# A change to a kernel

A Trainium2 kernel in raw Bass. Each change is traced through the code before it is run; then its result is given, and at the end why.

## The inputs

From the reference program:

~~~python
kernel_name = 'mk_gnn_resnorm_d1_gnn_r64_8cc6f9'
~~~

The reference program's inputs, by name, type and shape:

~~~text
x: float32 [100000, 128]
src: int32 [50000]
dst: int32 [50000]
edge_attr_20: float32 [50000, 20]
edge_weight: float32 [50000]
L0_gnn_W_in2f: float32 [128, 128]
L0_gnn_W_f1: float32 [20, 128]
L0_gnn_b_f1: float32 [128]
L0_gnn_W_f2: float32 [128, 128]
L0_gnn_b_f2: float32 [128]
L0_gnn_W_o1: float32 [128, 128]
L0_gnn_b_o1: float32 [128]
L0_gnn_W_o2: float32 [128, 128]
L0_gnn_b_o2: float32 [128]
~~~

## The kernel

This version passes the check below.

~~~python
import concourse.bass as bass
from concourse import mybir
from contextlib import ExitStack
def gnn_resnorm_kernel(nc, x, dstT, src, srcT, attrT, weightT, W_in2f, W_f1, b_f1, W_f2, b_f2,
                       W_o1, b_o1, W_o2, b_o2, out):
    f32, bf16, i32 = mybir.dt.float32, mybir.dt.bfloat16, mybir.dt.int32
    ALU = mybir.AluOpType
    ACT = mybir.ActivationFunctionType
    N, F = x.shape
    R, E = attrT.shape
    TE, NTILES = dstT.shape
    T = 4
    GE = T * TE
    NG = E // GE
    U = 4
    V = 6
    VS = 3
    NI = NG // U
    LEAD = 9
    NM = NI - LEAD
    assert NI * U == NG and NG * GE == E and NTILES * TE == E and F == 128
    MIX = ((0, (0, 1)), (1, (2,)), (2, (3, 4)), (3, (5,)))
    RING = (LEAD + 1) * U
    assert V % VS == 0 and V % 2 == 0 and 0 <= NG - NM * V <= U
    DUMP = GE
    CN = 12
    Q = CN // 4
    NCH = N // (128 * CN)
    NPP = NCH * CN
    ND = 128 * NPP
    TP, TN = 80, 2
    assert ND + TP * TN == N
    NS = 4
    KN = NCH // NS
    assert NCH == KN * NS + 1
    LOG2 = 0.6931471805599453
    EPS = 1e-5
    assert N + DUMP < (1 << 24)
    agg_dram = nc.dram_tensor("agg_dram", [N + DUMP, F], f32, kind="Internal").ap()
    ZN = 12
    NZ = (N + DUMP) // (128 * ZN)
    ZREST = N + DUMP - NZ * 128 * ZN
    assert ZREST % ZN == 0 and ZREST // ZN <= 128
    def chunked(a):
        return a[0:ND, :].rearrange("(p c) f -> p (c f)", c=NPP)
    def rest(a):
        return a[ND:N, :].rearrange("(p c) f -> p (c f)", c=TN)
    x_ch, agg_ch, out_ch = chunked(x), chunked(agg_dram), chunked(out)
    def wait(engine, semaphore, count):
        if not isinstance(count, int) or count > 0:
            engine.wait_ge(semaphore, count)
    def after(i, j):
        return (i, j + 1) if j + 1 < U else (i + 1, 0)
    ctx = ExitStack()
    with ctx:
        def sb(name, shape, dt=f32):
            return ctx.enter_context(nc.sbuf_tensor(name, shape, dt))
        def sem(name):
            return ctx.enter_context(nc.semaphore(name))
        w_in = sb("w_in", [F, F])
        w_f1 = sb("w_f1", [R, F])
        w_f2 = sb("w_f2", [F, F])
        w_o1 = sb("w_o1", [F, F])
        w_o2 = sb("w_o2", [F, F])
        bf1_col = sb("bf1_col", [F, 1])
        bo1_col = sb("bo1_col", [F, 1])
        b_rows = sb("b_rows", [1, 2, F])
        c_rows = sb("c_rows", [1, 2, F])
        c_parts = sb("c_parts", [1, 2, 3, F], bf16)
        c3 = sb("c3", [3, 2, T, F], bf16)
        ones3 = sb("ones3", [3, 128], bf16)
        neg_bf1, neg_bo1 = sb("neg_bf1", [F, 1]), sb("neg_bo1", [F, 1])
        left_f1, left_o1 = sb("left_f1", [F, 1]), sb("left_o1", [F, 1])
        ident = sb("ident", [128, 128])
        zeros = sb("zeros", [128, ZN * F])
        weight = sb("weight", [TE, NTILES])
        src_col = sb("src_col", [TE, NTILES], i32)
        src_f = sb("src_f", [TE, NTILES])
        dump_i = sb("dump_i", [TE, T], i32)
        dump = sb("dump", [TE, T])
        not_after = sb("not_after", [TE, GE])
        dst_idx = [sb(f"dst_idx{j}", [TE, T], i32) for j in range(U)]
        attr = [sb(f"attr{j}", [R, GE]) for j in range(U)]
        xg = [sb(f"xg{j}", [TE, T, F]) for j in range(U)]
        e1 = sb("e1", [F, GE])
        s1 = [sb(f"s1_{k}", [F, GE]) for k in range(2)]
        xt = [sb(f"xt{k}", [F, GE]) for k in range(2)]
        h = sb("h", [TE, T, F])
        msg = sb("msg", [128, RING * T * F])
        src_row = [sb(f"src_row{v}", [128, GE], i32) for v in range(VS)]
        SAME_AT = [TE * t * (t + 1) // 2 for t in range(T + 1)]
        same = [sb(f"same{k}", [TE, SAME_AT[T]]) for k in range(2)]
        rank = [sb(f"rank{k}", [TE, T]) for k in range(2)]
        dumped = sb("dumped", [TE, T])
        agg_idx = [sb(f"agg_idx{v}", [TE, T], i32) for v in range(VS)]
        sums = [sb(f"sums{v}", [TE, T, F]) for v in range(VS)]
        xn = [sb(f"xn{s}", [128, CN, F]) for s in range(NS)]
        an, rows_out = ([msg[:, n * CN * F:(n + 1) * CN * F].rearrange("p (c f) -> p c f", c=CN)
                         for n in range(a, a + NS)] for a in (0, NS))
        at = [sb(f"at{k}", [F, 512]) for k in range(2)]
        s2 = [sb(f"s2_{k}", [F, 512]) for k in range(2)]
        e2 = [sb(f"e2_{k}", [F, 512]) for k in range(2)]
        stats = sb("stats", [128, CN, 6])
        dmean = sb("dmean", [128, CN])
        msum = [sb(f"msum{k}", [128, CN]) for k in range(2)]
        m2 = sb("m2", [128, CN])
        var = [sb(f"var{k}", [128, CN]) for k in range(2)]
        rstd0 = [sb(f"rstd0_{k}", [128, CN]) for k in range(2)]
        newton = sb("newton", [128, CN])
        rstd = [sb(f"rstd{k}", [128, CN]) for k in range(2)]
        nmr = [sb(f"nmr{k}", [128, CN]) for k in range(2)]
        bank = [ctx.enter_context(nc.psum_tensor(f"bank{n}", [128, 512], f32)) for n in range(8)]
        z1_ps, xt_ps, h_ps, w_ps, sum_ps = bank[0:5]
        c_ps = bank[7]
        at_ps, z2_ps, y_ps = bank[0:2], bank[2:4], bank[4:6]
        weights_in = sem("weights_in")
        edges_in = sem("edges_in")
        c3_in = sem("c3_in")
        dst_in = [sem(f"dst_in{j}") for j in range(U)]
        src_in = [sem(f"src_in{v}") for v in range(VS)]
        attr_in = [sem(f"attr_in{j}") for j in range(U)]
        xg_in = [sem(f"xg_in{j}") for j in range(U)]
        zeroed = sem("zeroed")
        added = sem("added")
        xn_in = [sem(f"xn_in{s}") for s in range(NS)]
        an_in = [sem(f"an_in{s}") for s in range(NS)]
        out_done = [sem(f"out_done{s}") for s in range(NS)]
        zeros_set = sem("zeros_set")
        pool_consts = sem("pool_consts")
        dve_consts = sem("dve_consts")
        left_ready = sem("left_ready")
        split_step = sem("split_step")
        c_parts_ready = sem("c_parts_ready")
        gather_turns = sem("gather_turns")
        add_turns = sem("add_turns")
        z1_ready = sem("z1_ready")
        abs1_ready = sem("abs1_ready")
        e1_ready = sem("e1_ready")
        l1_ready = sem("l1_ready")
        s1_ready = sem("s1_ready")
        xtp_ready = sem("xtp_ready")
        xt_ready = sem("xt_ready")
        hp_ready = sem("hp_ready")
        h_ready = sem("h_ready")
        w_ready = sem("w_ready")
        msg_ready = sem("msg_ready")
        same_ready = sem("same_ready")
        dumped_ready = sem("dumped_ready")
        agg_idx_ready = sem("agg_idx_ready")
        sump_ready = sem("sump_ready")
        sums_ready = sem("sums_ready")
        atp_ready = sem("atp_ready")
        at_ready = sem("at_ready")
        z2_ready = sem("z2_ready")
        abs2_ready = sem("abs2_ready")
        e2_ready = sem("e2_ready")
        l2_ready = sem("l2_ready")
        s2_ready = sem("s2_ready")
        y_ready = sem("y_ready")
        xy_ready = sem("xy_ready")
        stat_step = sem("stat_step")
        var_ready = sem("var_ready")
        lnvar_ready = sem("lnvar_ready")
        rough_ready = sem("rough_ready")
        norm_step = sem("norm_step")
        rstd_ready = sem("rstd_ready")
        norm_ready = sem("norm_ready")
        rows_ready = sem("rows_ready")
        normalise_turns = sem("normalise_turns")
        N_WEIGHTS = 9
        def batch(k, s, q, back):
            n = Q * s + q - back
            turns = n // (Q * NS)
            n -= turns * Q * NS
            return NS * (k + turns) + n // Q, n // Q, n % Q, Q * NS * (k + turns) + n
        def b_slot(s, q):
            return (Q * s + q) % 2
        def real(*at_batch):
            return not isinstance(at_batch[3], int) or at_batch[3] >= 0
        def node_loop(engine, step):
            for s in range(NS):
                for q in range(Q):
                    step(0, s, q)
            with engine.Fori(1, KN) as k:
                for s in range(NS):
                    for q in range(Q):
                        step(k, s, q)
            for q in range(Q):
                step(KN, 0, q)
        LAST = (KN, 0, Q - 1)
        REST = Q * NCH
        RS, RB = 1, REST % 2
        block = ctx.enter_context(nc.Block())
        @block.sync
        def _(sp):
            for j in range(U):
                sp.dma_start(dst_idx[j][:, :], dstT[:, j * T:(j + 1) * T]).then_inc(dst_in[j], 16)
                sp.dma_start(attr[j][:, :], attrT[:, j * GE:(j + 1) * GE]).then_inc(attr_in[j], 16)
            for t, a in ((w_f1, W_f1), (w_in, W_in2f), (w_f2, W_f2), (w_o1, W_o1), (w_o2, W_o2)):
                sp.dma_start(t[:, :], a).then_inc(weights_in, 16)
            sp.dma_start(bf1_col[:, :], b_f1.rearrange("(p a) -> p a", a=1)).then_inc(weights_in, 16)
            sp.dma_start(bo1_col[:, :], b_o1.rearrange("(p a) -> p a", a=1)).then_inc(weights_in, 16)
            sp.dma_start(b_rows[:, 0, :], b_f2.rearrange("(a n) -> a n", a=1)).then_inc(weights_in, 16)
            sp.dma_start(b_rows[:, 1, :], b_o2.rearrange("(a n) -> a n", a=1)).then_inc(weights_in, 16)
            sp.dma_start(weight[:, :], weightT).then_inc(edges_in, 16)
            sp.dma_start(src_col[:, :], srcT).then_inc(edges_in, 16)
            for v in range(VS):
                sp.dma_start(src_row[v][:, :], src[v * GE:(v + 1) * GE].partition_broadcast(128)).then_inc(src_in[v], 16)
            sp.wait_ge(c_parts_ready, 1)
            for k in range(2):
                for t in range(T):
                    sp.dma_start(c3[:, k, t, :], c_parts[0:1, k, :, :]).then_inc(c3_in, 16)
            def next_front(i, j):
                sp.wait_ge(xg_in[j], 16 * T * (i + 1))
                sp.dma_start(dst_idx[j][:, :], dstT[:, bass.ds((i + 1) * U * T + j * T, T)]).then_inc(dst_in[j], 16)
                sp.wait_ge(z1_ready, U * i + j + 1)
                sp.dma_start(attr[j][:, :], attrT[:, bass.ds((i + 1) * U * GE + j * GE, GE)]).then_inc(attr_in[j], 16)
            def next_back(s, b):
                m = V * s + b
                sp.wait_ge(same_ready, m + 1)
                sp.dma_start(src_row[b % VS][:, :],
                             src[bass.ds((m + VS) * GE, GE)].partition_broadcast(128)).then_inc(src_in[b % VS], 16)
            zero_ch = agg_dram[0:NZ * 128 * ZN, :].rearrange("(p c) f -> p (c f)", p=128)
            sp.wait_ge(zeros_set, 1)
            sp.dma_start(agg_dram[NZ * 128 * ZN:N + DUMP, :].rearrange("(p c) f -> p (c f)", c=ZN),
                         zeros[0:ZREST // ZN, :]).then_inc(zeroed, 16)
            def zero(n):
                sp.dma_start(zero_ch[:, bass.ds(n * ZN * F, ZN * F)], zeros[:, :]).then_inc(zeroed, 16)
            for n in range(NZ % LEAD):
                zero(n)
            with sp.Fori(0, LEAD) as i:
                for j in range(U):
                    for n in range(j * (NZ // LEAD) // U, (j + 1) * (NZ // LEAD) // U):
                        zero(i * (NZ // LEAD) + NZ % LEAD + n)
                    next_front(i, j)
            with sp.Fori(0, NM - 1) as s:
                for j, backs in MIX:
                    next_front(LEAD + s, j)
                    for b in backs:
                        next_back(s, b)
            for b in range(NG - V * (NM - 1) - VS):
                next_back(NM - 1, b)
            def load_x(c, s):
                sp.dma_start(xn[s][:, :, :].rearrange("p c f -> p (c f)"),
                             x_ch[:, bass.ds(c * CN * F, CN * F)]).then_inc(xn_in[s], 16)
            def load_agg(c, s):
                sp.dma_start(an[s][:, :, :].rearrange("p c f -> p (c f)"),
                             agg_ch[:, bass.ds(c * CN * F, CN * F)]).then_inc(an_in[s], 16)
            def store(c, s):
                sp.dma_start(out_ch[:, bass.ds(c * CN * F, CN * F)],
                             rows_out[s][:, :, :].rearrange("p c f -> p (c f)")).then_inc(out_done[s], 16)
            def step(c, s):
                if not isinstance(c, int) or c >= 2:
                    sp.wait_ge(rows_ready, c - 1)
                    store(c - 2, (s - 2) % NS)
                    if not isinstance(c, int) or c + 2 < NCH:
                        load_x(c + 2, (s + 2) % NS)
                sp.wait_ge(atp_ready, Q * (c + 1))
                if not isinstance(c, int) or c + 4 < NCH:
                    load_agg(c + 4, s)
            for s in range(NS):
                load_x(s, s)
            sp.wait_ge(added, 16 * NTILES)
            for s in range(NS):
                load_agg(s, s)
            for s in range(NS):
                step(s, s)
            with sp.Fori(1, KN - 1) as k:
                for s in range(NS):
                    step(NS * k + s, s)
            for s in range(NS):
                step(NS * (KN - 1) + s, s)
                if s == RS:
                    sp.dma_start(an[RS][0:TP, 0:TN, :].rearrange("p c f -> p (c f)"), rest(agg_dram)).then_inc(an_in[RS], 16)
            step(NCH - 1, 0)
            sp.dma_start(xn[RS][0:TP, 0:TN, :].rearrange("p c f -> p (c f)"), rest(x)).then_inc(xn_in[RS], 16)
            sp.wait_ge(rows_ready, NCH - 1)
            store(NCH - 2, (NCH - 2) % NS)
            sp.wait_ge(rows_ready, NCH)
            store(NCH - 1, 0)
            sp.wait_ge(rows_ready, NCH + 1)
            sp.dma_start(rest(out), rows_out[RS][0:TP, 0:TN, :].rearrange("p c f -> p (c f)")).then_inc(out_done[RS], 16)
            for s in range(NS):
                sp.wait_ge(out_done[s], 16 * (KN + (s in (0, RS))))
        @block.gpsimd
        def _(pool):
            def gather(i, j, tiles):
                for t in tiles:
                    pool.indirect_dma_start(
                        out=xg[j][:, t, :], out_offset=None, in_=x,
                        in_offset=bass.IndirectOffsetOnAxis(ap=dst_idx[j][:, t:t + 1], axis=0),
                    ).then_inc(xg_in[j], 16)
            def ready_to_gather(i, j):
                pool.wait_ge(dst_in[j], 16 * (i + 1))
                wait(pool, xtp_ready, U * (i - 1) + j + 1)
                pool.sem_inc(gather_turns, 1)
            def add(s, b):
                m = V * s + b
                pool.wait_ge(agg_idx_ready, m + 1)
                pool.wait_ge(sums_ready, m + 1)
                wait(pool, added, 16 * T * m)
                pool.sem_inc(add_turns, 1)
                for t in range(T):
                    pool.indirect_dma_start(
                        out=agg_dram, in_=sums[b % VS][:, t, :], in_offset=None,
                        out_offset=bass.IndirectOffsetOnAxis(ap=agg_idx[b % VS][:, t:t + 1], axis=0),
                        compute_op=ALU.add,
                    ).then_inc(added, 16)
            nc.gpsimd.memset(ident[:, :], 0.0).then_inc(pool_consts, 1)
            nc.gpsimd.memset(not_after[:, :], 1.0).then_inc(pool_consts, 1)
            ready_to_gather(0, 0)
            gather(0, 0, range(T))
            pool.wait_ge(pool_consts, 2)
            pool.affine_select(out=ident[:, :], in_=ident[:, :], compare_op=ALU.not_equal, fill=1.0,
                               base=0, pattern=[[-1, 128]], channel_multiplier=1).then_inc(pool_consts, 1)
            pool.affine_select(out=not_after[:, :], in_=not_after[:, :], compare_op=ALU.is_ge, fill=0.0,
                               base=GE - TE, pattern=[[-1, GE]], channel_multiplier=1).then_inc(pool_consts, 1)
            pool.iota(dump_i[:, :], pattern=[[TE, T]], base=N, channel_multiplier=1).then_inc(pool_consts, 1)
            for j in range(1, U):
                ready_to_gather(0, j)
                gather(0, j, range(T))
            with pool.Fori(1, LEAD + 1) as i:
                for j in range(U):
                    ready_to_gather(i, j)
                    gather(i, j, range(T))
            pool.wait_ge(zeroed, 16 * (NZ + 1))
            pool.sem_inc(add_turns, 1)
            def add_and_gather(s):
                for b in range(V):
                    add(s, b)
                    for g in range(b * U * T // V, (b + 1) * U * T // V):
                        if g % T == 0:
                            ready_to_gather(LEAD + s + 1, g // T)
                        gather(LEAD + s + 1, g // T, (g % T,))
            add_and_gather(0)
            with pool.Fori(1, NM - 1) as s:
                add_and_gather(s)
            for b in range(NG - V * (NM - 1)):
                add(NM - 1, b)
            def normalise(c, s, stores, P=128, C=CN):
                wait(pool, out_done[s], 16 * stores)
                pool.wait_ge(norm_ready, c + 1)
                pool.sem_inc(normalise_turns, 1)
                for r in range(C):
                    last = nc.gpsimd.tensor_scalar(rows_out[s][0:P, r, :], xn[s][0:P, r, :], rstd[s % 2][0:P, r:r + 1],
                                                   nmr[s % 2][0:P, r:r + 1], ALU.mult, ALU.add)
                last.then_inc(rows_ready, 1)
            for s in range(NS):
                normalise(s, s, 0)
            with pool.Fori(1, KN) as k:
                for s in range(NS):
                    normalise(NS * k + s, s, k)
            normalise(NCH - 1, 0, KN)
            normalise(NCH, RS, KN, TP, TN)
        @block.tensor
        def _(pe):
            pe.wait_ge(weights_in, 16 * N_WEIGHTS)
            pe.wait_ge(dve_consts, 1)
            nc.tensor.matmul(c_ps[0:1, 0:F], left_f1[:, :], w_f2[:, :], start=True, stop=True)
            nc.tensor.matmul(c_ps[0:1, F:2 * F], left_o1[:, :], w_o2[:, :], start=True, stop=True).then_inc(left_ready, 1)
            pe.wait_ge(pool_consts, 5)
            pe.wait_ge(c3_in, 16 * 2 * T)
            def filter_in(i, j):
                n = U * i + j
                pe.wait_ge(attr_in[j], 16 * (i + 1))
                wait(pe, s1_ready, n)
                nc.tensor.matmul(z1_ps[:, 0:GE], w_f1[:, :], attr[j][:, :], start=True, stop=True).then_inc(z1_ready, 1)
                pe.wait_ge(xg_in[j], 16 * T * (i + 1))
                wait(pe, xt_ready, n)
                for t in range(T):
                    last = nc.tensor.transpose(xt_ps[:, t * TE:(t + 1) * TE], xg[j][:, t, :], ident[0:TE, 0:TE])
                last.then_inc(xtp_ready, 1)
            def message(i, j):
                n = U * i + j
                pe.wait_ge(xt_ready, n + 1)
                wait(pe, h_ready, n)
                for t in range(T):
                    last = nc.tensor.matmul(h_ps[0:TE, t * F:(t + 1) * F], xt[j % 2][:, t * TE:(t + 1) * TE],
                                            w_in[:, :], start=True, stop=True)
                last.then_inc(hp_ready, 1)
                wait(pe, msg_ready, n)
                pe.wait_ge(s1_ready, n + 1)
                nc.tensor.matmul(w_ps[0:TE, :], ones3[:, 0:TE], c3[:, 0, :, :].rearrange("p t f -> p (t f)"),
                                 start=True, stop=False, skip_group_check=True)
                for t in range(T):
                    last = nc.tensor.matmul(w_ps[0:TE, t * F:(t + 1) * F], s1[j % 2][:, t * TE:(t + 1) * TE], w_f2[:, :],
                                            start=False, stop=(t == T - 1), skip_group_check=True)
                last.then_inc(w_ready, 1)
            def sum_group(s, b):
                m = V * s + b
                pe.wait_ge(same_ready, m + 1)
                wait(pe, sums_ready, m)
                for t in range(T):
                    for u in range(t, T):
                        last = nc.tensor.matmul(
                            sum_ps[0:TE, t * F:(t + 1) * F],
                            same[b % 2][:, SAME_AT[u] + t * TE:SAME_AT[u] + (t + 1) * TE],
                            msg[0:TE, bass.ds((m % RING) * (T * F) + u * F, F)], start=(u == t), stop=(u == T - 1))
                last.then_inc(sump_ready, 1)
            filter_in(0, 0)
            for j in range(U):
                filter_in(*after(0, j))
                message(0, j)
            with pe.Fori(1, LEAD) as i:
                for j in range(U):
                    filter_in(*after(i, j))
                    message(i, j)
            def both(s, last=False):
                for j, backs in MIX:
                    if not (last and j == U - 1):
                        filter_in(*after(LEAD + s, j))
                    message(LEAD + s, j)
                    for b in backs:
                        sum_group(s, b)
            both(0)
            with pe.Fori(1, NM - 1) as s:
                both(s)
            both(NM - 1, last=True)
            for b in range(V, NG - V * (NM - 1)):
                sum_group(NM - 1, b)
            pe.wait_ge(sums_ready, NG)
            def transpose_agg(c, s, q, b, k, P=128, tiles=4):
                pe.wait_ge(an_in[s], 16 * (k + 1))
                wait(pe, at_ready, b - 1)
                for t in range(tiles):
                    last = nc.tensor.transpose(at_ps[b_slot(s, q)][:, t * P:(t + 1) * P], an[s][0:P, 4 * q + t, :],
                                               ident[0:P, 0:P])
                last.then_inc(atp_ready, 1)
            def hidden(c, s, q, b, W=512):
                pe.wait_ge(at_ready, b + 1)
                wait(pe, s2_ready, b - 1)
                p = b_slot(s, q)
                nc.tensor.matmul(z2_ps[p][:, 0:W], w_o1[:, :], at[p][:, 0:W], start=True, stop=True).then_inc(z2_ready, 1)
            def update(c, s, q, b, P=128, tiles=4):
                pe.wait_ge(s2_ready, b + 1)
                wait(pe, xy_ready, b - 1)
                p = b_slot(s, q)
                nc.tensor.matmul(y_ps[p][0:P, 0:tiles * F], ones3[:, 0:P], c3[:, 1, 0:tiles, :].rearrange("p t f -> p (t f)"),
                                 start=True, stop=False, skip_group_check=True)
                for t in range(tiles):
                    last = nc.tensor.matmul(y_ps[p][0:P, t * F:(t + 1) * F], s2[p][:, t * P:(t + 1) * P], w_o2[:, :],
                                            start=False, stop=(t == tiles - 1), skip_group_check=True)
                last.then_inc(y_ready, 1)
            def step(k, s, q):
                transpose_agg(*batch(k, s, q, 0), k)
                for stage, back in ((hidden, 1), (update, 3)):
                    if real(*batch(k, s, q, back)):
                        stage(*batch(k, s, q, back))
            node_loop(pe, step)
            the_rest = (NCH, RS, 0, REST)
            transpose_agg(*the_rest, KN, TP, TN)
            hidden(*batch(*LAST, 0))
            update(*batch(*LAST, 2))
            hidden(*the_rest, TP * TN)
            update(*batch(*LAST, 1))
            update(*batch(*LAST, 0))
            update(*the_rest, TP, TN)
        @block.scalar
        def _(act):
            act.preload_act_table_set("natural_log_exp_and_others")
            act.wait_ge(weights_in, 16 * N_WEIGHTS)
            def abs1(i, j):
                n = U * i + j
                act.wait_ge(z1_ready, n + 1)
                wait(act, s1_ready, n)
                nc.scalar.activation(e1[:, :], z1_ps[:, 0:GE], ACT.Abs, bias=bf1_col[:, :]).then_inc(abs1_ready, 1)
            def exp1(i, j):
                act.wait_ge(abs1_ready, U * i + j + 1)
                nc.scalar.activation(e1[:, :], e1[:, :], ACT.Exp, scale=-1.0).then_inc(e1_ready, 1)
            def copy_xt(i, j):
                n = U * i + j
                act.wait_ge(xtp_ready, n + 1)
                wait(act, hp_ready, n - 1)
                nc.scalar.activation(xt[j % 2][:, :], xt_ps[:, 0:GE], ACT.Copy).then_inc(xt_ready, 1)
            def copy_h(i, j):
                n = U * i + j
                act.wait_ge(hp_ready, n + 1)
                wait(act, msg_ready, n)
                nc.scalar.activation(h[:, :, :].rearrange("p t f -> p (t f)"), h_ps[0:TE, :],
                                     ACT.Copy).then_inc(h_ready, 1)
            def ln1(i, j):
                act.wait_ge(e1_ready, U * i + j + 1)
                nc.scalar.activation(e1[:, :], e1[:, :], ACT.Ln, bias=1.0).then_inc(l1_ready, 1)
            def copy_sums(s, b):
                m = V * s + b
                act.wait_ge(sump_ready, m + 1)
                wait(act, added, 16 * T * (m - VS + 1))
                nc.scalar.activation(sums[b % VS][:, :, :].rearrange("p t f -> p (t f)"), sum_ps[0:TE, :],
                                     ACT.Copy).then_inc(sums_ready, 1)
            def front(i, j):
                abs1(*after(i, j))
                exp1(*after(i, j))
                copy_xt(*after(i, j))
                ln1(*after(i, j))
                copy_h(i, j)
            def both(s, last=False):
                for j, backs in MIX:
                    if last and j == U - 1:
                        copy_h(LEAD + s, j)
                    else:
                        front(LEAD + s, j)
                    for b in backs:
                        copy_sums(s, b)
            abs1(0, 0)
            exp1(0, 0)
            copy_xt(0, 0)
            ln1(0, 0)
            for j in range(U):
                front(0, j)
            with act.Fori(1, LEAD) as i:
                for j in range(U):
                    front(i, j)
            both(0)
            with act.Fori(1, NM - 1) as s:
                both(s)
            both(NM - 1, last=True)
            for b in range(V, NG - V * (NM - 1)):
                copy_sums(NM - 1, b)
            def copy_at(c, s, q, b, W=512):
                p = b_slot(s, q)
                act.wait_ge(atp_ready, b + 1)
                wait(act, z2_ready, b - 1)
                nc.scalar.activation(at[p][:, 0:W], at_ps[p][:, 0:W], ACT.Copy).then_inc(at_ready, 1)
            def abs2(c, s, q, b, W=512):
                p = b_slot(s, q)
                act.wait_ge(z2_ready, b + 1)
                wait(act, s2_ready, b - 1)
                nc.scalar.activation(e2[p][:, 0:W], z2_ps[p][:, 0:W], ACT.Abs, bias=bo1_col[:, :]).then_inc(abs2_ready, 1)
            def exp2(c, s, q, b, W=512):
                p = b_slot(s, q)
                act.wait_ge(abs2_ready, b + 1)
                nc.scalar.activation(e2[p][:, 0:W], e2[p][:, 0:W], ACT.Exp, scale=-1.0).then_inc(e2_ready, 1)
            def ln2(c, s, q, b, W=512):
                p = b_slot(s, q)
                act.wait_ge(e2_ready, b + 1)
                nc.scalar.activation(e2[p][:, 0:W], e2[p][:, 0:W], ACT.Ln, bias=1.0).then_inc(l2_ready, 1)
            def rough_rstd(c, s, P=128, C=CN):
                r0 = rstd0[s % 2][0:P, 0:C]
                act.wait_ge(var_ready, c + 1)
                nc.scalar.activation(r0, var[s % 2][0:P, 0:C], ACT.Ln).then_inc(lnvar_ready, 1)
                act.wait_ge(lnvar_ready, c + 1)
                nc.scalar.activation(r0, r0, ACT.Exp, scale=-0.5).then_inc(rough_ready, 1)
            def step(k, s, q):
                for stage, back in ((copy_at, 0), (abs2, 1), (ln2, 2), (exp2, 1)):
                    if real(*batch(k, s, q, back)):
                        stage(*batch(k, s, q, back))
                c, cs, cq, b = batch(k, s, q, 4)
                if cq == Q - 1 and real(c, cs, cq, b):
                    rough_rstd(c, cs)
            node_loop(act, step)
            the_rest = (NCH, RS, 0, REST)
            copy_at(*the_rest, TP * TN)
            abs2(*batch(*LAST, 0))
            ln2(*batch(*LAST, 1))
            exp2(*batch(*LAST, 0))
            rough_rstd(NCH - 2, NS - 1)
            abs2(*the_rest, TP * TN)
            exp2(*the_rest, TP * TN)
            ln2(*batch(*LAST, 0))
            ln2(*the_rest, TP * TN)
            rough_rstd(NCH - 1, 0)
            rough_rstd(NCH, RS, TP, TN)
        @block.vector
        def _(dve):
            nc.vector.memset(zeros[:, :], 0.0).then_inc(zeros_set, 1)
            nc.vector.memset(ones3[:, :], 1.0)
            dve.wait_ge(weights_in, 16 * N_WEIGHTS)
            nc.vector.tensor_scalar(neg_bf1[:, :], bf1_col[:, :], -1.0, None, ALU.mult)
            nc.vector.tensor_scalar(neg_bo1[:, :], bo1_col[:, :], -1.0, None, ALU.mult)
            nc.vector.tensor_scalar(left_f1[:, :], bf1_col[:, :], -LOG2, None, ALU.add)
            nc.vector.tensor_scalar(left_o1[:, :], bo1_col[:, :], -LOG2, None, ALU.add).then_inc(dve_consts, 1)
            dve.wait_ge(left_ready, 1)
            nc.vector.tensor_tensor(c_rows[:, :, :], c_ps[0:1, 0:2 * F].rearrange("p (k f) -> p k f", k=2),
                                    b_rows[:, :, :], ALU.add).then_inc(split_step, 1)
            for part in range(3):
                dve.wait_ge(split_step, 1 + 2 * part)
                nc.vector.tensor_copy(c_parts[:, :, part, :], c_rows[:, :, :]).then_inc(
                    c_parts_ready if part == 2 else split_step, 1)
                if part < 2:
                    dve.wait_ge(split_step, 2 + 2 * part)
                    nc.vector.tensor_tensor(c_rows[:, :, :], c_rows[:, :, :], c_parts[:, :, part, :],
                                            ALU.subtract).then_inc(split_step, 1)
            dve.wait_ge(edges_in, 16 * 2)
            nc.vector.tensor_copy(src_f[:, :], src_col[:, :]).then_inc(dve_consts, 1)
            dve.wait_ge(pool_consts, 5)
            nc.vector.tensor_copy(dump[:, :], dump_i[:, :]).then_inc(dve_consts, 1)
            dve.wait_ge(dve_consts, 3)
            def softplus1(i, j):
                n = U * i + j
                dve.wait_ge(l1_ready, n + 1)
                wait(dve, w_ready, n - 1)
                nc.vector.scalar_tensor_tensor(s1[j % 2][:, :], z1_ps[:, 0:GE], neg_bf1[:, :], e1[:, :],
                                               ALU.max, ALU.add).then_inc(s1_ready, 1)
            def message(i, j):
                dve.wait_ge(h_ready, U * i + j + 1)
                dve.wait_ge(w_ready, U * i + j + 1)
                ring = ((U * i + j) % RING) * (T * F)
                for t in range(T):
                    last = nc.vector.scalar_tensor_tensor(
                        msg[0:TE, bass.ds(ring + t * F, F)], w_ps[0:TE, t * F:(t + 1) * F],
                        weight[:, bass.ds(U * T * i + T * j + t, 1)], h[:, t, :], ALU.mult, ALU.mult)
                last.then_inc(msg_ready, 1)
            def mark(s, b):
                m = V * s + b
                dve.wait_ge(src_in[b % VS], 16 * (V // VS * s + b // VS + 1))
                wait(dve, sump_ready, m - 1)
                for u in range(T):
                    last = nc.vector.scalar_tensor_tensor(
                        same[b % 2][:, SAME_AT[u]:SAME_AT[u + 1]], src_row[b % VS][0:TE, 0:TE * (u + 1)],
                        src_f[:, bass.ds(T * m + u, 1)], not_after[:, GE - TE * (u + 1):GE],
                        ALU.is_equal, ALU.mult, accum_out=rank[b % 2][:, u:u + 1])
                last.then_inc(same_ready, 1)
            def index(s, b):
                m = V * s + b
                dve.wait_ge(same_ready, m + 1)
                nc.vector.scalar_tensor_tensor(dumped[:, :], rank[b % 2][:, :], 1.5, dump[:, :],
                                               ALU.is_gt, ALU.mult).then_inc(dumped_ready, 1)
                dve.wait_ge(dumped_ready, m + 1)
                wait(dve, added, 16 * T * (m - VS + 1))
                nc.vector.tensor_tensor(agg_idx[b % VS][:, :], dumped[:, :], src_f[:, bass.ds(T * m, T)],
                                        ALU.max).then_inc(agg_idx_ready, 1)
            def front(i, j):
                softplus1(*after(i, j))
                message(i, j)
            def both(s, last=False):
                for j, backs in MIX:
                    mark(s, backs[0])
                    if not (last and j == U - 1):
                        softplus1(*after(LEAD + s, j))
                    message(LEAD + s, j)
                    index(s, backs[0])
                    for b in backs[1:]:
                        mark(s, b)
                        index(s, b)
            softplus1(0, 0)
            for j in range(U):
                front(0, j)
            with dve.Fori(1, LEAD) as i:
                for j in range(U):
                    front(i, j)
            both(0)
            with dve.Fori(1, NM - 1) as s:
                both(s)
            both(NM - 1, last=True)
            for b in range(V, NG - V * (NM - 1)):
                mark(NM - 1, b)
                index(NM - 1, b)
            def softplus2(c, s, q, b, W=512):
                p = b_slot(s, q)
                dve.wait_ge(l2_ready, b + 1)
                wait(dve, y_ready, b - 1)
                nc.vector.scalar_tensor_tensor(s2[p][:, 0:W], z2_ps[p][:, 0:W], neg_bo1[:, :], e2[p][:, 0:W],
                                               ALU.max, ALU.add).then_inc(s2_ready, 1)
            def residual(c, s, q, b, loads, P=128, tiles=4):
                rows = xn[s][0:P, 4 * q:4 * q + tiles, :]
                if q == 0:
                    dve.wait_ge(xn_in[s], 16 * loads)
                dve.wait_ge(y_ready, b + 1)
                nc.vector.tensor_tensor(rows, y_ps[b_slot(s, q)][0:P, 0:tiles * F].rearrange("p (t f) -> p t f", t=tiles),
                                        rows, ALU.add).then_inc(xy_ready, 1)
                dve.wait_ge(xy_ready, b + 1)
                for r in range(4 * q, 4 * q + tiles):
                    last = nc.vector.bn_stats(stats[0:P, r, :], xn[s][0:P, r, :])
                return last
            def moments(c, s, P=128, C=CN):
                mean_e, m2_e, mean_o, m2_o = (stats[0:P, 0:C, m] for m in (1, 2, 4, 5))
                dve.wait_ge(stat_step, 4 * c + 1)
                nc.vector.tensor_tensor(dmean[0:P, 0:C], mean_e, mean_o, ALU.subtract)
                nc.vector.tensor_tensor(msum[s % 2][0:P, 0:C], mean_e, mean_o, ALU.add)
                nc.vector.tensor_tensor(m2[0:P, 0:C], m2_e, m2_o, ALU.add).then_inc(stat_step, 1)
                dve.wait_ge(stat_step, 4 * c + 2)
                nc.vector.tensor_tensor(dmean[0:P, 0:C], dmean[0:P, 0:C], dmean[0:P, 0:C], ALU.mult).then_inc(stat_step, 1)
                dve.wait_ge(stat_step, 4 * c + 3)
                nc.vector.scalar_tensor_tensor(m2[0:P, 0:C], dmean[0:P, 0:C], F / 4.0, m2[0:P, 0:C],
                                               ALU.mult, ALU.add).then_inc(stat_step, 1)
                dve.wait_ge(stat_step, 4 * c + 4)
                wait(dve, rstd_ready, c - 1)
                nc.vector.tensor_scalar(var[s % 2][0:P, 0:C], m2[0:P, 0:C], 1.0 / F, EPS,
                                        ALU.mult, ALU.add).then_inc(var_ready, 1)
            def refine(c, s, P=128, C=CN):
                r0, r, v = (a[s % 2][0:P, 0:C] for a in (rstd0, rstd, var))
                dve.wait_ge(rough_ready, c + 1)
                nc.vector.tensor_tensor(newton[0:P, 0:C], r0, r0, ALU.mult).then_inc(norm_step, 1)
                dve.wait_ge(norm_step, 2 * c + 1)
                nc.vector.scalar_tensor_tensor(newton[0:P, 0:C], newton[0:P, 0:C], -0.5, v,
                                               ALU.mult, ALU.mult).then_inc(norm_step, 1)
                dve.wait_ge(norm_step, 2 * c + 2)
                wait(dve, rows_ready, c - 1)
                nc.vector.scalar_tensor_tensor(r, newton[0:P, 0:C], 1.5, r0, ALU.add, ALU.mult).then_inc(rstd_ready, 1)
                dve.wait_ge(rstd_ready, c + 1)
                nc.vector.scalar_tensor_tensor(nmr[s % 2][0:P, 0:C], msum[s % 2][0:P, 0:C], -0.5, r,
                                               ALU.mult, ALU.mult).then_inc(norm_ready, 1)
            def sum_up(k, s, q):
                c, cs, cq, b = batch(k, s, q, 3)
                if real(c, cs, cq, b):
                    turn = k if Q * s + q >= 3 else k - 1
                    last = residual(c, cs, cq, b, turn + 1)
                    if cq == Q - 1:
                        last.then_inc(stat_step, 1)
                        moments(c, cs)
                c, cs, cq, b = batch(k, s, q, 5)
                if cq == Q - 1 and real(c, cs, cq, b):
                    refine(c, cs)
            def step(k, s, q):
                if real(*batch(k, s, q, 2)):
                    softplus2(*batch(k, s, q, 2))
                sum_up(k, s, q)
            node_loop(dve, step)
            the_rest = (NCH, RS, 0, REST)
            softplus2(*batch(*LAST, 1))
            residual(*batch(*LAST, 2), KN + 1)
            softplus2(*batch(*LAST, 0))
            residual(*batch(*LAST, 1), KN + 1)
            refine(NCH - 2, NS - 1)
            softplus2(*the_rest, TP * TN)
            residual(*batch(*LAST, 0), KN + 1).then_inc(stat_step, 1)
            moments(NCH - 1, 0)
            residual(*the_rest, KN + 1, TP, TN).then_inc(stat_step, 1)
            moments(NCH, RS, TP, TN)
            refine(NCH - 1, 0)
            refine(NCH, RS, TP, TN)
def kernel(x, src, dst, edge_attr_20, edge_weight, L0_gnn_W_in2f, L0_gnn_W_f1, L0_gnn_b_f1, L0_gnn_W_f2,
           L0_gnn_b_f2, L0_gnn_W_o1, L0_gnn_b_o1, L0_gnn_W_o2, L0_gnn_b_o2):
    import numpy as _np
    import concourse.bacc as _bacc
    from concourse import mybir as _mybir
    from concourse.bass_utils import run_bass_kernel_spmd as _run
    TILE = 125
    def tiled(a):
        return _np.ascontiguousarray(_np.asarray(a).reshape(-1, TILE).T)
    arrays = {
        "x": x, "dstT": tiled(dst), "src": src, "srcT": tiled(src),
        "attrT": _np.asarray(edge_attr_20).T, "weightT": tiled(edge_weight),
        "W_in2f": L0_gnn_W_in2f, "W_f1": L0_gnn_W_f1, "b_f1": L0_gnn_b_f1, "W_f2": L0_gnn_W_f2,
        "b_f2": L0_gnn_b_f2, "W_o1": L0_gnn_W_o1, "b_o1": L0_gnn_b_o1, "W_o2": L0_gnn_W_o2, "b_o2": L0_gnn_b_o2,
    }
    arrays = {k: _np.ascontiguousarray(v) for k, v in arrays.items()}
    nc = _bacc.Bacc("TRN2", target_bir_lowering=False, num_devices=1)
    args = [nc.dram_tensor(k, a.shape, _mybir.dt.from_np(a.dtype), kind="ExternalInput").ap()
            for k, a in arrays.items()]
    out = nc.dram_tensor("out", arrays["x"].shape, _mybir.dt.float32, kind="ExternalOutput").ap()
    gnn_resnorm_kernel(nc, *args, out)
    r = _run(nc, [arrays], core_ids=[0])
    return r.results[0]["out"]
~~~

## The check

Each version is built for the chip and then run in the instruction-level simulator with its race detector on. The run must end, and the outputs must be finite and agree with the reference within bounds. A version can fail by a data race, a semaphore race, a deadlock, NaN or inf, wrong values, a read of memory that it has not written, or a refusal by the build. The simulator fills memory that was never written with NaN and refuses most reads of bytes that still belong to an earlier tile.

## Change 1, to the kernel above

~~~diff
--- before.py
+++ after.py
@@ -32,6 +32,7 @@
     assert ND + TP * TN == N
     NS = 4
     KN = NCH // NS
+    assert Q * NS % 6 == 0
     assert NCH == KN * NS + 1
     LOG2 = 0.6931471805599453
     EPS = 1e-5
@@ -99,7 +100,7 @@
                          for n in range(a, a + NS)] for a in (0, NS))
         at = [sb(f"at{k}", [F, 512]) for k in range(2)]
         s2 = [sb(f"s2_{k}", [F, 512]) for k in range(2)]
-        e2 = [sb(f"e2_{k}", [F, 512]) for k in range(2)]
+        e2 = [sb(f"e2_{k}", [F, 512]) for k in range(3)]
         stats = sb("stats", [128, CN, 6])
         dmean = sb("dmean", [128, CN])
         msum = [sb(f"msum{k}", [128, CN]) for k in range(2)]
@@ -112,7 +113,7 @@
         bank = [ctx.enter_context(nc.psum_tensor(f"bank{n}", [128, 512], f32)) for n in range(8)]
         z1_ps, xt_ps, h_ps, w_ps, sum_ps = bank[0:5]
         c_ps = bank[7]
-        at_ps, z2_ps, y_ps = bank[0:2], bank[2:4], bank[4:6]
+        at_ps, z2_ps, y_ps = bank[0:2], bank[2:5], bank[5:7]
         weights_in = sem("weights_in")
         edges_in = sem("edges_in")
         c3_in = sem("c3_in")
@@ -158,11 +159,15 @@
         s2_ready = sem("s2_ready")
         y_ready = sem("y_ready")
         xy_ready = sem("xy_ready")
-        stat_step = sem("stat_step")
+        stats_ready = sem("stats_ready")
+        moments_ready = sem("moments_ready")
+        square_ready = sem("square_ready")
+        m2_ready = sem("m2_ready")
+        newton_1_ready = sem("newton_1_ready")
+        newton_2_ready = sem("newton_2_ready")
         var_ready = sem("var_ready")
         lnvar_ready = sem("lnvar_ready")
         rough_ready = sem("rough_ready")
-        norm_step = sem("norm_step")
         rstd_ready = sem("rstd_ready")
         norm_ready = sem("norm_ready")
         rows_ready = sem("rows_ready")
@@ -175,6 +180,8 @@
             return NS * (k + turns) + n // Q, n // Q, n % Q, Q * NS * (k + turns) + n
         def b_slot(s, q):
             return (Q * s + q) % 2
+        def z_slot(s, q):
+            return (Q * s + q) % 3
         def real(*at_batch):
             return not isinstance(at_batch[3], int) or at_batch[3] >= 0
         def node_loop(engine, step):
@@ -428,9 +435,9 @@
                 last.then_inc(atp_ready, 1)
             def hidden(c, s, q, b, W=512):
                 pe.wait_ge(at_ready, b + 1)
-                wait(pe, s2_ready, b - 1)
-                p = b_slot(s, q)
-                nc.tensor.matmul(z2_ps[p][:, 0:W], w_o1[:, :], at[p][:, 0:W], start=True, stop=True).then_inc(z2_ready, 1)
+                wait(pe, s2_ready, b - 2)
+                p, z = b_slot(s, q), z_slot(s, q)
+                nc.tensor.matmul(z2_ps[z][:, 0:W], w_o1[:, :], at[p][:, 0:W], start=True, stop=True).then_inc(z2_ready, 1)
             def update(c, s, q, b, P=128, tiles=4):
                 pe.wait_ge(s2_ready, b + 1)
                 wait(pe, xy_ready, b - 1)
@@ -522,18 +529,18 @@
                 wait(act, z2_ready, b - 1)
                 nc.scalar.activation(at[p][:, 0:W], at_ps[p][:, 0:W], ACT.Copy).then_inc(at_ready, 1)
             def abs2(c, s, q, b, W=512):
-                p = b_slot(s, q)
+                z = z_slot(s, q)
                 act.wait_ge(z2_ready, b + 1)
-                wait(act, s2_ready, b - 1)
-                nc.scalar.activation(e2[p][:, 0:W], z2_ps[p][:, 0:W], ACT.Abs, bias=bo1_col[:, :]).then_inc(abs2_ready, 1)
+                wait(act, s2_ready, b - 2)
+                nc.scalar.activation(e2[z][:, 0:W], z2_ps[z][:, 0:W], ACT.Abs, bias=bo1_col[:, :]).then_inc(abs2_ready, 1)
             def exp2(c, s, q, b, W=512):
-                p = b_slot(s, q)
+                z = z_slot(s, q)
                 act.wait_ge(abs2_ready, b + 1)
-                nc.scalar.activation(e2[p][:, 0:W], e2[p][:, 0:W], ACT.Exp, scale=-1.0).then_inc(e2_ready, 1)
+                nc.scalar.activation(e2[z][:, 0:W], e2[z][:, 0:W], ACT.Exp, scale=-1.0).then_inc(e2_ready, 1)
             def ln2(c, s, q, b, W=512):
-                p = b_slot(s, q)
+                z = z_slot(s, q)
                 act.wait_ge(e2_ready, b + 1)
-                nc.scalar.activation(e2[p][:, 0:W], e2[p][:, 0:W], ACT.Ln, bias=1.0).then_inc(l2_ready, 1)
+                nc.scalar.activation(e2[z][:, 0:W], e2[z][:, 0:W], ACT.Ln, bias=1.0).then_inc(l2_ready, 1)
             def rough_rstd(c, s, P=128, C=CN):
                 r0 = rstd0[s % 2][0:P, 0:C]
                 act.wait_ge(var_ready, c + 1)
@@ -544,7 +551,7 @@
                 for stage, back in ((copy_at, 0), (abs2, 1), (ln2, 2), (exp2, 1)):
                     if real(*batch(k, s, q, back)):
                         stage(*batch(k, s, q, back))
-                c, cs, cq, b = batch(k, s, q, 4)
+                c, cs, cq, b = batch(k, s, q, 5)
                 if cq == Q - 1 and real(c, cs, cq, b):
                     rough_rstd(c, cs)
             node_loop(act, step)
@@ -553,10 +560,10 @@
             abs2(*batch(*LAST, 0))
             ln2(*batch(*LAST, 1))
             exp2(*batch(*LAST, 0))
-            rough_rstd(NCH - 2, NS - 1)
             abs2(*the_rest, TP * TN)
             exp2(*the_rest, TP * TN)
             ln2(*batch(*LAST, 0))
+            rough_rstd(NCH - 2, NS - 1)
             ln2(*the_rest, TP * TN)
             rough_rstd(NCH - 1, 0)
             rough_rstd(NCH, RS, TP, TN)
@@ -646,10 +653,10 @@
                 mark(NM - 1, b)
                 index(NM - 1, b)
             def softplus2(c, s, q, b, W=512):
-                p = b_slot(s, q)
+                p, z = b_slot(s, q), z_slot(s, q)
                 dve.wait_ge(l2_ready, b + 1)
                 wait(dve, y_ready, b - 1)
-                nc.vector.scalar_tensor_tensor(s2[p][:, 0:W], z2_ps[p][:, 0:W], neg_bo1[:, :], e2[p][:, 0:W],
+                nc.vector.scalar_tensor_tensor(s2[p][:, 0:W], z2_ps[z][:, 0:W], neg_bo1[:, :], e2[z][:, 0:W],
                                                ALU.max, ALU.add).then_inc(s2_ready, 1)
             def residual(c, s, q, b, loads, P=128, tiles=4):
                 rows = xn[s][0:P, 4 * q:4 * q + tiles, :]
@@ -658,67 +665,90 @@
                 dve.wait_ge(y_ready, b + 1)
                 nc.vector.tensor_tensor(rows, y_ps[b_slot(s, q)][0:P, 0:tiles * F].rearrange("p (t f) -> p t f", t=tiles),
                                         rows, ALU.add).then_inc(xy_ready, 1)
+            def statistics(c, s, q, b, P=128, tiles=4):
                 dve.wait_ge(xy_ready, b + 1)
                 for r in range(4 * q, 4 * q + tiles):
                     last = nc.vector.bn_stats(stats[0:P, r, :], xn[s][0:P, r, :])
-                return last
+                last.then_inc(stats_ready, 1)
             def moments(c, s, P=128, C=CN):
                 mean_e, m2_e, mean_o, m2_o = (stats[0:P, 0:C, m] for m in (1, 2, 4, 5))
-                dve.wait_ge(stat_step, 4 * c + 1)
+                dve.wait_ge(stats_ready, Q * (c + 1) if P == 128 else REST + 1)
                 nc.vector.tensor_tensor(dmean[0:P, 0:C], mean_e, mean_o, ALU.subtract)
                 nc.vector.tensor_tensor(msum[s % 2][0:P, 0:C], mean_e, mean_o, ALU.add)
-                nc.vector.tensor_tensor(m2[0:P, 0:C], m2_e, m2_o, ALU.add).then_inc(stat_step, 1)
-                dve.wait_ge(stat_step, 4 * c + 2)
-                nc.vector.tensor_tensor(dmean[0:P, 0:C], dmean[0:P, 0:C], dmean[0:P, 0:C], ALU.mult).then_inc(stat_step, 1)
-                dve.wait_ge(stat_step, 4 * c + 3)
+                nc.vector.tensor_tensor(m2[0:P, 0:C], m2_e, m2_o, ALU.add).then_inc(moments_ready, 1)
+            def square_dmean(c, s, P=128, C=CN):
+                dve.wait_ge(moments_ready, c + 1)
+                nc.vector.tensor_tensor(dmean[0:P, 0:C], dmean[0:P, 0:C], dmean[0:P, 0:C], ALU.mult).then_inc(square_ready, 1)
+            def join_m2(c, s, P=128, C=CN):
+                dve.wait_ge(square_ready, c + 1)
                 nc.vector.scalar_tensor_tensor(m2[0:P, 0:C], dmean[0:P, 0:C], F / 4.0, m2[0:P, 0:C],
-                                               ALU.mult, ALU.add).then_inc(stat_step, 1)
-                dve.wait_ge(stat_step, 4 * c + 4)
+                                               ALU.mult, ALU.add).then_inc(m2_ready, 1)
+            def variance(c, s, P=128, C=CN):
+                dve.wait_ge(m2_ready, c + 1)
                 wait(dve, rstd_ready, c - 1)
                 nc.vector.tensor_scalar(var[s % 2][0:P, 0:C], m2[0:P, 0:C], 1.0 / F, EPS,
                                         ALU.mult, ALU.add).then_inc(var_ready, 1)
-            def refine(c, s, P=128, C=CN):
-                r0, r, v = (a[s % 2][0:P, 0:C] for a in (rstd0, rstd, var))
+            def newton_1(c, s, P=128, C=CN):
+                r0 = rstd0[s % 2][0:P, 0:C]
                 dve.wait_ge(rough_ready, c + 1)
-                nc.vector.tensor_tensor(newton[0:P, 0:C], r0, r0, ALU.mult).then_inc(norm_step, 1)
-                dve.wait_ge(norm_step, 2 * c + 1)
-                nc.vector.scalar_tensor_tensor(newton[0:P, 0:C], newton[0:P, 0:C], -0.5, v,
-                                               ALU.mult, ALU.mult).then_inc(norm_step, 1)
-                dve.wait_ge(norm_step, 2 * c + 2)
+                nc.vector.tensor_tensor(newton[0:P, 0:C], r0, r0, ALU.mult).then_inc(newton_1_ready, 1)
+            def newton_2(c, s, P=128, C=CN):
+                dve.wait_ge(newton_1_ready, c + 1)
+                nc.vector.scalar_tensor_tensor(newton[0:P, 0:C], newton[0:P, 0:C], -0.5, var[s % 2][0:P, 0:C],
+                                               ALU.mult, ALU.mult).then_inc(newton_2_ready, 1)
+            def newton_3(c, s, P=128, C=CN):
+                dve.wait_ge(newton_2_ready, c + 1)
                 wait(dve, rows_ready, c - 1)
-                nc.vector.scalar_tensor_tensor(r, newton[0:P, 0:C], 1.5, r0, ALU.add, ALU.mult).then_inc(rstd_ready, 1)
+                nc.vector.scalar_tensor_tensor(rstd[s % 2][0:P, 0:C], newton[0:P, 0:C], 1.5, rstd0[s % 2][0:P, 0:C],
+                                               ALU.add, ALU.mult).then_inc(rstd_ready, 1)
+            def shift(c, s, P=128, C=CN):
                 dve.wait_ge(rstd_ready, c + 1)
-                nc.vector.scalar_tensor_tensor(nmr[s % 2][0:P, 0:C], msum[s % 2][0:P, 0:C], -0.5, r,
+                nc.vector.scalar_tensor_tensor(nmr[s % 2][0:P, 0:C], msum[s % 2][0:P, 0:C], -0.5, rstd[s % 2][0:P, 0:C],
                                                ALU.mult, ALU.mult).then_inc(norm_ready, 1)
-            def sum_up(k, s, q):
-                c, cs, cq, b = batch(k, s, q, 3)
-                if real(c, cs, cq, b):
+            def chunk_work(k, s, q, parts):
+                for back, part in parts:
+                    c, cs, cq, b = batch(k, s, q, back)
+                    if cq == Q - 1 and real(c, cs, cq, b):
+                        part(c, cs)
+            def step(k, s, q):
+                if real(*batch(k, s, q, 3)):
                     turn = k if Q * s + q >= 3 else k - 1
-                    last = residual(c, cs, cq, b, turn + 1)
-                    if cq == Q - 1:
-                        last.then_inc(stat_step, 1)
-                        moments(c, cs)
-                c, cs, cq, b = batch(k, s, q, 5)
-                if cq == Q - 1 and real(c, cs, cq, b):
-                    refine(c, cs)
-            def step(k, s, q):
+                    residual(*batch(k, s, q, 3), turn + 1)
+                chunk_work(k, s, q, ((7, shift), (4, moments), (5, variance), (6, newton_1)))
                 if real(*batch(k, s, q, 2)):
                     softplus2(*batch(k, s, q, 2))
-                sum_up(k, s, q)
+                chunk_work(k, s, q, ((4, square_dmean), (6, newton_2)))
+                if real(*batch(k, s, q, 3)):
+                    statistics(*batch(k, s, q, 3))
+                chunk_work(k, s, q, ((4, join_m2), (6, newton_3)))
             node_loop(dve, step)
-            the_rest = (NCH, RS, 0, REST)
+            the_rest, last, before = (NCH, RS, 0, REST), (NCH - 1, 0), (NCH - 2, NS - 1)
+            residual(*batch(*LAST, 2), KN + 1)
+            shift(NCH - 3, NS - 2)
+            moments(*before)
             softplus2(*batch(*LAST, 1))
-            residual(*batch(*LAST, 2), KN + 1)
+            square_dmean(*before)
+            statistics(*batch(*LAST, 2))
+            join_m2(*before)
+            residual(*batch(*LAST, 1), KN + 1)
+            variance(*before)
             softplus2(*batch(*LAST, 0))
-            residual(*batch(*LAST, 1), KN + 1)
-            refine(NCH - 2, NS - 1)
+            statistics(*batch(*LAST, 1))
+            residual(*batch(*LAST, 0), KN + 1)
+            newton_1(*before)
             softplus2(*the_rest, TP * TN)
-            residual(*batch(*LAST, 0), KN + 1).then_inc(stat_step, 1)
-            moments(NCH - 1, 0)
-            residual(*the_rest, KN + 1, TP, TN).then_inc(stat_step, 1)
-            moments(NCH, RS, TP, TN)
-            refine(NCH - 1, 0)
-            refine(NCH, RS, TP, TN)
+            newton_2(*before)
+            statistics(*batch(*LAST, 0))
+            newton_3(*before)
+            residual(*the_rest, KN + 1, TP, TN)
+            shift(*before)
+            for part in (moments, square_dmean, join_m2, variance):
+                part(*last)
+            statistics(*the_rest, TP, TN)
+            for part in (newton_1, newton_2, newton_3, shift):
+                part(*last)
+            for part in (moments, square_dmean, join_m2, variance, newton_1, newton_2, newton_3, shift):
+                part(NCH, RS, TP, TN)
 def kernel(x, src, dst, edge_attr_20, edge_weight, L0_gnn_W_in2f, L0_gnn_W_f1, L0_gnn_b_f1, L0_gnn_W_f2,
            L0_gnn_b_f2, L0_gnn_W_o1, L0_gnn_b_o1, L0_gnn_W_o2, L0_gnn_b_o2):
     import numpy as _np
~~~

### Trace

1. The diff in order.
 - A new assert `Q * NS % 6 == 0`.
 - `e2` goes from 2 to 3 buffers.
 - `z2_ps` takes banks 2 to 4 and `y_ps` takes banks 5 and 6.
 - `stat_step` and `norm_step` give way to six semaphores.
 - `z_slot` is added.
 - TensorE `hidden` uses `z2_ps[z]` and waits for `s2_ready, b - 2`.
 - ScalarE `abs2`, `exp2` and `ln2` use slot z; `rough_rstd` moves from back 4 to back 5, and later in the tail.
 - VectorE `residual` loses its `bn_stats` to `statistics`; `moments` and `refine` split into eight parts, reordered in loop and tail.

2. Build items. Q = 12 // 4 = 3 and NS = 4, so 12 % 6 = 0 and the assert holds. The new `e2` adds 512 × 4 = 2048 bytes per partition. The asserts on NG bound it to 100..108, so the edge arrays are about 1.7 KiB each. The large items (`msg` 80 KiB, `xn` 24 KiB, the rest about 85 KiB) stay well under the roughly 208 KiB usable. Semaphores grow by 4, to about 80. No use of `stat_step` or `norm_step` remains, and no caller chains `.then_inc` on `residual`, which now returns nothing.

3. Does `z_slot` follow b? With Q = 3, `(Q * s + q) % 3` is q, and b = 12k + 3s + q, so b % 3 = q. A borrowed batch such as `batch(1, 0, 0, 1)` gives n = 11, q = 2, b = 11, slot 2. The rest batch `(NCH, 1, 0, 3*NCH)` gives slot 0, and 3·NCH % 3 = 0. The three slots rotate without a break, the tail included.

4. Can `hidden` overwrite a bank still being read? Bank z was last used by b - 3. `wait(pe, s2_ready, b - 2)` is met once `softplus2(b-3)` completes. That instruction waits for `l2_ready`, so `abs2(b-3)` is finished too. For b = 2 the count is 0 and bank 4 was `sum_ps`; `pe.wait_ge(sums_ready, NG)` before the node phase means every `copy_sums` read is over. Banks 5 and 6 had no edge-phase user. `c_ps` is bank 7. The Trainium skill says different engines on one bank and quadrant collide; each bank's successive users here are chained by semaphores.

5. `abs2(b)` writes `e2[z]`, last read by `softplus2(b-3)`; `act.wait_ge`-style `s2_ready, b - 2` covers it. `ln2(i-2)` sits between `abs2(i-1)` and `exp2(i-1)` on other slots. `s2[p]` and `at[p]` still have two slots, with the old waits on `y_ready, b - 1` and `z2_ready, b - 1`.

6. Is `stats`, a single buffer, overwritten too soon? For chunk c, `moments` runs at VectorE step 3c+6. `statistics` for batch 3(c+1) also runs at step 3c+6, later in the step. Between them `square_dmean` waits for `moments_ready, c + 1`, so the reads have completed. `moments` waits for `stats_ready` 3(c+1), reached by batch 3c+2 at step 3c+5. The rest waits for REST + 1, which is the total number of `statistics` calls. Each increment comes from VectorE alone.

7. Are the small temporaries safe across steps?
 - `dmean`: `join_m2` reads it at 3c+6; `variance` at 3c+7 waits for `m2_ready`; the next write is at 3c+9.
 - `m2`: read by `variance` at 3c+7; `newton_1` at 3c+8 waits for `rough_ready`, which follows `var_ready`.
 - `newton`: read by `newton_3` at 3c+8; `shift` at 3c+9 waits for `rstd_ready`; the next write is at 3c+11.
 - `msum[s % 2]`: `shift(c)` reads at 3c+9, and `moments(c+2)` overwrites at 3c+12. No wait names `norm_ready` between them, yet `square_dmean(c+1)` at 3c+9 waits for the `moments_ready` of `moments(c+1)`, a VectorE instruction issued after `shift(c)`, and the Trainium skill describes that engine's queue as strict FIFO. The write after the read is ordered. The read after the write is covered by `moments_ready`.

8. Cross-engine small buffers. `variance(c)` overwrites the `var` slot of c-2 after `rstd_ready, c - 1`, so `newton_2(c-2)` and the ScalarE read are over. `rough_rstd(c)` overwrites `rstd0`, still read by `newton_3(c-2)`; it waits for `var_ready, c + 1`, and `variance(c)` waited for that `newton_3`. `rstd` and `nmr` are guarded by `rows_ready, c - 1` in `newton_3`, which precedes `shift`.

9. Does the new loop order form a cycle? At step i VectorE does `residual(i-3)` before `softplus2(i-2)`. The residual needs `update(i-3)` at TensorE step i, which needs `softplus2(i-3)` from VectorE step i-1. Ahead of it, `hidden(i-1)` needs `copy_at(i-1)` and `softplus2(i-4)`, both earlier. ScalarE's rough for batch i-5 waits for `variance`, at VectorE step i, which precedes `softplus2(i-2)` and needs only TensorE step i. `newton_1` waits one step later. No backward edge appears.

10. Do store and load waits still turn over with `shift` later? `load_x(c+2)` needs `rows_ready` c-1, so `shift(c-2)` at VectorE step 3c+3; its first reader is step 3c+9. `load_agg(c+4)` passes the same wait and is first needed at TensorE step 3c+12. Both have slack.

11. The first turns: at k = 0 negative b values are plain integers and `real` skips them. At k = 1 the deepest back, 7, borrows from k = 0, giving q = 2 at c = 1, which is valid.

12. The tail, with L = 12KN + 2 the last loop step. That step finishes `newton_3(NCH-3)`. The tail then does `residual(L-2)`, `shift(NCH-3)`, `moments(NCH-2)`, matching step L+1. Steps L+2 and L+3 follow with `variance`, then the Newton parts of NCH-2. ScalarE did rough for NCH-3 at step L-1 and has NCH-2, NCH-1 and NCH left; all three are printed. ScalarE's `abs2(*the_rest)` needs `softplus2(L-2)`, done in the loop; `ln2(L)` comes before rough(NCH-2), so `softplus2(L)` is not starved. `variance(NCH-2)` needs `update(L-1)`, behind `hidden(the_rest)`, whose `copy_at` is already issued. Rest `xn` needs `rows_ready` NCH-2, met after `shift(NCH-3)`. `newton_3` for NCH waits for rows NCH-1, after `shift(*before)`. The tail ends without a cycle.

13. The rest chunk writes `stats[0:80, 0:2]` after `moments(*last)` has been waited on by `square_dmean`. Its `moments` uses P = 80 and C = 2, so only written rows enter, and its slots are odd as NCH is odd.

14. No fault emerged. The riskiest new access is `hidden` into a third bank with the loosened wait, closed by `wait(pe, s2_ready, b - 2)` together with the `sums_ready` wait for bank 4. The forecast is that the version passes, with a small residue for the `msum` reuse.

Verdict before the run: it passes the check (chance of passing: 92 in 100).

### Result

The version passed the check.

## Why change 1 passed

A near version deadlocked:

~~~text
DeadlockException: Deadlock detected!
simulate(): machine quiescent with 7 timeline(s) still parked — deadlock:
  Core 0: DVE waits for an instruction of its own.
  The program has branches, so an instruction said to be still to come may never run.
  Core 0: DVE is stuck at I-5101 (EventSemaphore, just before kernel.py:689): m2_ready (Sem168) is 63 and must be >= 64. DVE I-5147 (TensorScalarPtr, kernel.py:684) would add 1, but comes 31 instructions after this wait, on the same engine; 1 more instruction would add to it.
[cut]
~~~

From that version to this one:

~~~diff
--- before.py
+++ after.py
@@ -561,8 +561,8 @@
             ln2(*batch(*LAST, 1))
             exp2(*batch(*LAST, 0))
-            rough_rstd(NCH - 2, NS - 1)
             abs2(*the_rest, TP * TN)
             exp2(*the_rest, TP * TN)
             ln2(*batch(*LAST, 0))
+            rough_rstd(NCH - 2, NS - 1)
             ln2(*the_rest, TP * TN)
             rough_rstd(NCH - 1, 0)
@@ -725,22 +725,24 @@
             the_rest, last, before = (NCH, RS, 0, REST), (NCH - 1, 0), (NCH - 2, NS - 1)
             residual(*batch(*LAST, 2), KN + 1)
+            shift(NCH - 3, NS - 2)
+            moments(*before)
+            softplus2(*batch(*LAST, 1))
+            square_dmean(*before)
+            statistics(*batch(*LAST, 2))
+            join_m2(*before)
+            residual(*batch(*LAST, 1), KN + 1)
             variance(*before)
-            softplus2(*batch(*LAST, 1))
-            statistics(*batch(*LAST, 2))
-            residual(*batch(*LAST, 1), KN + 1)
+            softplus2(*batch(*LAST, 0))
+            statistics(*batch(*LAST, 1))
+            residual(*batch(*LAST, 0), KN + 1)
             newton_1(*before)
-            softplus2(*batch(*LAST, 0))
+            softplus2(*the_rest, TP * TN)
             newton_2(*before)
-            statistics(*batch(*LAST, 1))
+            statistics(*batch(*LAST, 0))
             newton_3(*before)
-            residual(*batch(*LAST, 0), KN + 1)
+            residual(*the_rest, KN + 1, TP, TN)
             shift(*before)
-            softplus2(*the_rest, TP * TN)
-            statistics(*batch(*LAST, 0))
-            moments(*last)
-            square_dmean(*last)
-            join_m2(*last)
-            variance(*last)
-            residual(*the_rest, KN + 1, TP, TN)
+            for part in (moments, square_dmean, join_m2, variance):
+                part(*last)
             statistics(*the_rest, TP, TN)
             for part in (newton_1, newton_2, newton_3, shift):
~~~

The place easiest to break is the vector engine's hand-off from loop to tail. The code numbers `m2_ready` by chunk, and `variance(c)` waits for `c + 1`; the message's wait for 64 means chunk 63, so NCH - 2 = 63, NCH = 65 and KN = 16. The last loop step is batch 194. There `moments`, `square_dmean` and `join_m2` look 4 back, to batch 190, which has q = 1, so they are skipped. Chunk 63 ends with batch 191, so its parts fall due one step later, in the tail.

The passing tail issues `moments(*before)`, `square_dmean(*before)` and `join_m2(*before)` ahead of `variance(*before)`, and `shift(NCH - 3, NS - 2)` for chunk 62.

The near version had none of these four calls. Its message shows `m2_ready` at 63 (chunks 0 to 62), the wait for 64, and the next increment 31 instructions later on the same engine. That is `join_m2(*last)`; the one more is most likely the rest chunk's `join_m2`. The vector engine issues its instructions in order, so it cannot reach them. The rule follows from the code and the message: a counted wait needs enough increments ahead of it, or from another engine.

The trace in hindsight. The forecast was right. Step 12 decided it: it placed `moments(NCH-2)` at step L+1, in the tail, which is where the near version had left it out. It did not name `m2_ready` 63 against 64, but step 6's count by chunk leads there. The result settles step 14's doubt about `msum` for the simulator: no race was reported when `moments(c+2)` rewrites a slot that `shift(c)` has read. For the chip, not run here, that reuse rests on the same wait: `square_dmean(c+1)` waits for the `moments_ready` of `moments(c+1)`, which is issued after `shift(c)` in the Trainium skill's strict FIFO.

To carry over. When a software-pipelined loop gets deeper stages, list for its last step which chunk each `back` reaches, and check that the hand-written tail issues every remaining part, producers before the waits that count them on the same in-order engine.
